# A change to a kernel

A Trainium2 kernel in raw Bass. Each change is traced through the code before it is run; then its result is given, and at the end why.

## The inputs

From the reference program:

~~~python
kernel_name = 'mk_gnn_resnorm_d4_gnn_r8_ad32a9'
~~~

The reference program's inputs, by name, type and shape:

~~~text
x: float32 [6250, 256]
src: int32 [100000]
dst: int32 [100000]
edge_type_8: int32 [100000]
L0_gnn_weight: float32 [8, 256, 256]
L0_gnn_h_bias: float32 [256]
L0_gnn_loop_weight: float32 [256, 256]
L1_gnn_W_l: float32 [256, 256]
L1_gnn_b_l: float32 [256]
L1_gnn_W_r: float32 [256, 256]
L1_gnn_gamma: float32 [256]
L1_gnn_beta: float32 [256]
L2_gnn_W0: float32 [256, 256]
L2_gnn_al0: float32 [4, 64]
L2_gnn_ar0: float32 [4, 64]
L2_gnn_W1: float32 [256, 256]
L2_gnn_al1: float32 [4, 64]
L2_gnn_ar1: float32 [4, 64]
L2_gnn_W2: float32 [256, 256]
L2_gnn_al2: float32 [4, 64]
L2_gnn_ar2: float32 [4, 64]
L3_gnn_W: float32 [256, 256]
~~~

## The kernel

This version passes the check below. Parts that the changes do not touch are left out, as marked.

~~~python
import concourse.bass as bass
from concourse import mybir
from contextlib import ExitStack
FP = mybir.dt.float32
BF = mybir.dt.bfloat16
I32 = mybir.dt.int32
ALU = mybir.AluOpType
ACT = mybir.ActivationFunctionType
AX = mybir.AxisListType
P = 128
N = 6250
E = 100000
D = 256
H = 4
DH = D // H
R = 8
NB = -(-N // P)
NBA = NB + 1
NP = NBA * P
LAST = N - (NB - 1) * P
T = -(-E // P)
# ... lines 22 to 28 stand in the diff
SP_ = SC * P
RT = SC * P
NODST = 7000
NF = 5
BIG = 3.0e38
W4 = D + H
LN_EPS = 1e-5
BN_EPS = 1e-5
L2_EPS = 1e-12
HALF = 0.5 ** 0.5
class Chain:
    def __init__(self, eng, sem, at=0, passed=None):
        self.eng, self.sem, self.at, self.n, self.passed = eng, sem, at, 0, passed
    def link(self, ins, plain=False):
        self.n += 1
        ins.then_inc(self.sem, 1)
        if plain:
            wait_apart(self.eng, self.sem, self.at + self.n, self.passed)
        else:
            self.eng.wait_ge(self.sem, self.at + self.n)
def wait_apart(eng, sem, value, passed):
    eng.wait_ge(sem, value)
    eng.sem_inc(passed, 1)
def build(nc, x, src, dst, etype, w_rel, h_bias, w_loop, w_l, b_l, w_r, gamma, beta,
# ... lines 53 to 55 left out
    def sb(name, shape, dt, c=None):
        return (c or ctx).enter_context(nc.sbuf_tensor(name, shape, dt))
    def sem(name):
        if name not in sems:
            sems[name] = nc.alloc_semaphore(name=name)
        return sems[name]
# ... lines 62 to 70 left out
                    while numbers and numbers[0] == hi + 1:
                        hi = numbers.pop(0)
                    pool.sem_clear(range(lo, hi + 1))
        for s in sems.values():
            nc.release_semaphore(s)
        sems.clear()
    cur = sb("cur", [P, NBA, D], FP)
    agg = sb("agg", [P, NBA, W4], FP)
    row0 = sb("row0", [P, SP_], I32)
# ... lines 80 to 86 stand in the diff
    dinv = sb("dinv", [P, NBA], FP)
    ident = sb("ident", [P, P], FP)
    iota_f = sb("iota_f", [P, P], FP)
    iota_p = sb("iota_p", [P, 1], FP)
    ones = sb("ones", [P, P], FP)
    eps = sb("eps", [P, 1], FP)
    ps = [ctx.enter_context(nc.psum_tensor(f"ps{i}", [P, 512], FP)) for i in range(8)]
    table0 = nc.dram_tensor("table0", (R * NP, D), FP, kind="Internal").ap()
    tables = [nc.dram_tensor(f"table{i}", (NP, W4 if i in (2, 3, 4) else D), FP, kind="Internal").ap()
              for i in range(1, 6)]
    tiles_dram = nc.dram_tensor("tiles_dram", (RT, NF * P), FP, kind="Internal").ap()
    dloc_dram = nc.dram_tensor("dloc_dram", (SP_, P), BF, kind="Internal").ap()
    starts_dram = nc.dram_tensor("starts_dram", (SP_, P), BF, kind="Internal").ap()
    ends_dram = nc.dram_tensor("ends_dram", (SP_, P), BF, kind="Internal").ap()
    x2_dram = nc.dram_tensor("x2_dram", (NBA * P, D), FP, kind="Internal").ap()
    def raw_edges(c):
# ... lines 103 to 108 left out
        m, ld, st, ch_sem = sem("raw_memset"), sem("raw_loaded"), sem("raw_stored"), sem("raw_chain")
# ... lines 110 to 112 left out
        with nc.Block() as block:
            @block.gpsimd
            def _(pool):
# ... lines 116 to 121 left out
                nc.gpsimd.memset(ident[:], 0.0)
# ... lines 123 to 125 left out
                nc.gpsimd.affine_select(out=ident[:], in_=ident[:], compare_op=ALU.not_equal, fill=1.0,
                                        base=0, pattern=[[-1, P]], channel_multiplier=1)
                nc.gpsimd.iota(iota_f[:], [[1, P]], base=0, channel_multiplier=0,
                               allow_small_or_imprecise_dtypes=True)
                nc.gpsimd.iota(iota_p[:], [[0, 1]], base=0, channel_multiplier=1,
# ... lines 131 to 154 left out
        with nc.Block() as block:
            @block.vector
            def _(dve):
                ch = Chain(dve, ch_sem)
# ... lines 159 to 161 left out
                ch.link(nc.vector.scalar_tensor_tensor(out=f[:, :, 2, :], in0=f[:, :, 2, :], scalar=float(NP),
                                                       in1=f[:, :, 1, :], op0=ALU.mult, op1=ALU.add))
# ... lines 164 to 172 left out
    def make_steps(c, f):
# ... lines 174 to 181 left out
        zero = sb("zero", [P, NB], FP, c)
        cum = sb("cum", [P, NB], FP, c)
        cum0 = sb("cum0", [P, NB], FP, c)
        shift = sb("shift", [P, NB], FP, c)
        step = sb("step", [P, SC], FP, c)
        ind = sb("ind", [P, SC, NB], FP, c)
        ind0 = sb("ind0", [P, SC, NB], FP, c)
        blk = sb("blk", [P, SC], FP, c)
        til = sb("til", [P, SC], FP, c)
# ... lines 191 to 196 stand in the diff
        with nc.Block() as block:
            @block.gpsimd
            def _(pool):
                nc.gpsimd.iota(thr[:], [[P, NB]], base=0, channel_multiplier=0,
                               allow_small_or_imprecise_dtypes=True)
                nc.gpsimd.iota(step[:], [[P, SC]], base=0, channel_multiplier=1,
                               allow_small_or_imprecise_dtypes=True)
                nc.gpsimd.memset(zero[:], 0.0).then_inc(a_s, 1)
            @block.vector
            def _(dve):
                ch = Chain(dve, ch_sem)
                dve.wait_ge(a_s, 1)
                nc.vector.tensor_tensor(cmp_hi[:], f[:, 0:CH, 0, P - 1:P].rearrange("p c o -> p o c").to_broadcast([P, NB, CH]),
                                        thr[:].unsqueeze(2).to_broadcast([P, NB, CH]), ALU.is_lt)
                ch.link(nc.vector.tensor_scalar(num[:], thr[:], float(P), None, ALU.add))
                ch.link(nc.vector.tensor_tensor(cmp_lo[:], f[:, 0:CH, 0, 0:1].rearrange("p c o -> p o c").to_broadcast([P, NB, CH]),
                                                num[:].unsqueeze(2).to_broadcast([P, NB, CH]), ALU.is_lt))
                nc.vector.tensor_reduce(cnt[:, 0:NB], cmp_hi[:], op=ALU.add, axis=AX.X)
                ch.link(nc.vector.tensor_reduce(cnt[:, NB:2 * NB], cmp_lo[:], op=ALU.add, axis=AX.X))
                nc.vector.tensor_copy(first[:], zero[:]).then_inc(b_s, 1)
                dve.wait_ge(g_s, 1)
                ch.link(nc.vector.tensor_copy(cnt[:], ps[0][:, 0:2 * NB]))
                ch.link(nc.vector.tensor_copy(first[:], cnt[:, 0:NB]))
                ch.link(nc.vector.tensor_tensor(num[:], cnt[:, NB:2 * NB], first[:], ALU.subtract))
# ... lines 221 to 224 left out
                ch.link(nc.vector.tensor_tensor(num[:], num[:], odd[:], ALU.add))
                ch.link(nc.vector.tensor_tensor_scan(cum[:], num[:], zero[:], 0.0, ALU.add, ALU.add))
                ch.link(nc.vector.tensor_tensor(cum0[:], cum[:], num[:], ALU.subtract))
                ch.link(nc.vector.tensor_tensor(shift[:], first[:], cum0[:], ALU.subtract))
                nc.vector.tensor_tensor(ind[:], cum[:].unsqueeze(1).to_broadcast([P, SC, NB]),
                                        step[:].unsqueeze(2).to_broadcast([P, SC, NB]), ALU.is_le)
                ch.link(nc.vector.tensor_tensor(ind0[:], cum0[:].unsqueeze(1).to_broadcast([P, SC, NB]),
                                                step[:].unsqueeze(2).to_broadcast([P, SC, NB]), ALU.is_le))
                nc.vector.tensor_reduce(blk[:], ind[:], op=ALU.add, axis=AX.X)
                ch.link(nc.vector.tensor_tensor(ind0[:], ind0[:], ind[:], ALU.subtract))
                ch.link(nc.vector.tensor_tensor(ind0[:], ind0[:], shift[:].unsqueeze(1).to_broadcast([P, SC, NB]), ALU.mult))
                ch.link(nc.vector.tensor_reduce(til[:], ind0[:], op=ALU.add, axis=AX.X))
                ch.link(nc.vector.tensor_tensor(til[:], til[:], step[:], ALU.add))
                nc.vector.tensor_scalar(blk128[:], blk[:], float(P), None, ALU.mult)
                nc.vector.tensor_copy(til_i[:], til[:]).then_inc(t_s, 1)
            @block.tensor
            def _(pe):
                pe.wait_ge(b_s, 1)
                nc.tensor.matmul(ps[0][:, 0:2 * NB], ones[:], cnt[:], start=True, stop=True).then_inc(g_s, 1)
        sf = f
        ok = sb("ok", [P, SC, P], FP, c)
        d16 = sb("d16", [P, SC, P], BF, c)
        mrow = sb("mrow", [P, SC, P], FP, c)
        starts16 = sb("starts16", [P, SC, P], BF, c)
        ends16 = sb("ends16", [P, SC, P], BF, c)
        gth, cal, st = tiles_gathered, sem("steps_rows"), sem("steps_stored")
        with nc.Block() as block:
            @block.gpsimd
            def _(pool):
                for k in range(SC):
                    nc.gpsimd.indirect_dma_start(
                        out=sf[:, k, :, :].rearrange("p f e -> p (f e)"), out_offset=None, in_=tiles_dram,
                        in_offset=bass.IndirectOffsetOnAxis(ap=til_i[:, k:k + 1], axis=0)).then_inc(gth, 16)
                pool.wait_ge(gth, 16 * SC)
        ch2 = sem("rows_chain")
        with nc.Block() as block:
            @block.vector
            def _(dve):
                ch = Chain(dve, ch2)
                d = sf[:, :, 0, :]
                ch.link(nc.vector.tensor_tensor(d, d, blk128[:].unsqueeze(2).to_broadcast([P, SC, P]), ALU.subtract))
                ch.link(nc.vector.tensor_scalar(ok[:], d, 0.0, None, ALU.is_ge))
                ch.link(nc.vector.scalar_tensor_tensor(out=ok[:], in0=d, scalar=float(P), in1=ok[:],
                                                       op0=ALU.is_lt, op1=ALU.mult))
                ch.link(nc.vector.scalar_tensor_tensor(out=d, in0=d, scalar=1.0, in1=ok[:], op0=ALU.add, op1=ALU.mult))
                ch.link(nc.vector.tensor_scalar(d, d, -1.0, None, ALU.add))
                nc.vector.tensor_copy(d16[:], d)
                nc.vector.tensor_scalar(mrow[:], ok[:], BIG, -BIG, ALU.mult, ALU.add)
                ch.link(nc.vector.tensor_tensor(sf[:, :, 3, :], sf[:, :, 3, :], ok[:], ALU.mult))
                nc.vector.tensor_tensor(sf[:, :, 4, :], sf[:, :, 4, :], ok[:], ALU.mult)
                ch.link(nc.vector.tensor_tensor(ok[:], ok[:], sf[:, :, 3, :], ALU.subtract))
                ch.link(nc.vector.tensor_scalar(starts16[:], sf[:, :, 3, :], -BIG, None, ALU.mult))
                nc.vector.tensor_scalar(ends16[:], sf[:, :, 4, :], -BIG, None, ALU.mult).then_inc(cal, 1)
# ... lines 278 to 284 left out
        tr, cp = sem("turned"), sem("turned_copied")
        with nc.Block() as block:
            @block.tensor
            def _(pe):
                for k in range(SC):
                    if k:
                        pe.wait_ge(cp, 2 * k)
                    for j, a in enumerate((sf[:, k, 0, :], mrow[:, k, :], sf[:, k, 1, :], sf[:, k, 2, :])):
                        nc.tensor.transpose(ps[j][:, 0:P], a, ident[:]).then_inc(tr, 1)
                    nc.tensor.transpose(ps[4][:, 0:P], ok[:, k, :], ident[:])
                    nc.tensor.transpose(ps[5][0:1, 0:P], blk[:, k:k + 1], ident[:]).then_inc(tr, 1)
            @block.vector
            def _(dve):
                for k in range(SC):
                    col = slice(k * P, (k + 1) * P)
                    dve.wait_ge(tr, 5 * k + 5)
                    nc.vector.tensor_copy(dloc[:, col], ps[0][:, 0:P])
# ... lines 302 to 314 stand in the diff
                ch.link(nc.vector.tensor_copy(pk[:, 0, :], b[:, 0, :]))
                for j in range(1, 4):
                    ch.link(nc.vector.scalar_tensor_tensor(out=pk[:, 0, :], in0=pk[:, j, :], scalar=float(64 << (j - 1)),
                                                           in1=pk[:, 0, :], op0=ALU.mult, op1=ALU.add))
                ch.link(nc.vector.tensor_copy(packed[:], pk[:, 0, :]))
    def pair_blocks(eng, k):
        r = eng.value_load(packed[0:1, bass.ds(k, 1)], min_val=0, max_val=511)
        why = "make_steps numbers the blocks from 0 to NB"
# ... lines 323 to 348 left out
    def gather_batches(pool, rows, width, table, stage, staged, pair_done, base):
        def batch(i, u):
            k = i * NBUF + u
            pool.wait_ge(staged[u], i * 16 + 16)
            for j in range(U):
                if j % 2 == 0:
                    wait_apart(pool, pair_done, k * (U // 2) + (j // 2 + 1), waits_met)
                nc.gpsimd.indirect_dma_start(
                    out=rows[:, u, j, 0:width], out_offset=None, in_=table,
                    in_offset=bass.IndirectOffsetOnAxis(ap=stage[:, u, j:j + 1], axis=0),
                ).then_inc(slot_full[u * U + j], 16)
        each_batch(pool, batch)
    def stage_indices(sp, index, stage, staged, base):
        def batch(i, u, reused=True):
# ... lines 363 to 366 left out
            sp.dma_start(stage[:, u, :], index[:, bass.ds(k * U, U)]).then_inc(staged[u], 16)
# ... lines 368 to 374 left out
    def aggregate(name, table, index, with_deg):
        c = ExitStack()
        width = D + 1 if with_deg else D
        rows = sb(f"rows_{name}", [P, NBUF, U, width], FP, c)
        hot = sb(f"hot_{name}", [P, NBUF, U, P], FP, c)
        stage = sb(f"stage_{name}", [P, NBUF, U], I32, c)
        hot_ready, pair_done, added = sem(f"hot_{name}"), sem(f"pair_{name}"), sem(f"added_{name}")
        staged, ones_set = [sem(f"staged_{name}{u}") for u in range(NBUF)], sem(f"ones_{name}")
# ... lines 383 to 385 left out
        credit = NBUF * U // 2
        with nc.Block() as block:
            @block.gpsimd
            def _(pool):
                if with_deg:
                    nc.gpsimd.memset(rows[:, :, :, D:D + 1], 1.0).then_inc(ones_set, 1)
                nc.gpsimd.memset(hot[:], 0.0).then_inc(pair_done, credit)
                gather_batches(pool, rows, D, table, stage, staged, pair_done, base)
# ... lines 394 to 397 left out
            def _(dve):
                nc.vector.memset(agg[:], 0.0).then_inc(added, U // 2)
                dve.wait_ge(pair_done, credit)
                def early(i, u):
                    k = i * NBUF + u
                    dve.wait_ge(pair_done, (k + 1) * (U // 2))
# ... lines 404 to 407 left out
                def late(i, u):
                    k = i * NBUF + u
                    blocks = pair_blocks(dve, k)
                    for j in range(U // 2):
                        dve.wait_ge(pair_done, k * (U // 2) + (credit + j + 1))
                        dve.wait_ge(added, k * (U // 2) + (U // 2 + j))
                        acc = agg[:, bass.ds(blocks[j], 1), 0:width].rearrange("p o w -> p (o w)")
                        nc.vector.tensor_tensor(acc, acc, ps[j][:, 0:width], ALU.add).then_inc(added, 1)
                ahead(dve, early, late)
            @block.tensor
            def _(pe):
                if with_deg:
                    pe.wait_ge(ones_set, 1)
                def batch(i, u):
                    k = i * NBUF + u
                    pe.wait_ge(hot_ready, k + 1)
                    for j in range(U // 2):
                        pe.wait_ge(added, k * (U // 2) + (j + 1))
                        for s in (2 * j, 2 * j + 1):
                            pe.wait_ge(slot_full[u * U + s], i * 16 + 16 * (base[u] + 1))
                            mm = nc.tensor.matmul(ps[j][:, 0:width], hot[:, u, s, :], rows[:, u, s, :],
                                                  start=s % 2 == 0, stop=s % 2 == 1)
                        mm.then_inc(pair_done, 1)
                each_batch(pe, batch)
        c.close()
    G = 5
    def load(name, pairs, gp=()):
        s = sem(f"load_{name}")
        with nc.Block() as block:
            @block.sync
            def _(sp):
                for out_, in_ in pairs:
                    sp.dma_start(out_, in_).then_inc(s, 16)
                sp.wait_ge(s, 16 * len(pairs))
# ... lines 442 to 451 left out
    def project(name, weights, widths, fill, fill_links, on_act, on_dve, dve_links=0, ob=None, table=None, keep=False):
# ... lines 453 to 455 left out
        filled, turned, xt_ready, mm_done = (sem(f"{q}_{name}") for q in ("filled", "turned", "xt", "mm"))
        taken_a, taken_d, kept, ob_free = (sem(f"{q}_{name}") for q in ("takena", "takend", "kept", "obfree"))
        fch, dch = sem(f"fillchain_{name}"), sem(f"takechain_{name}")
        stored = [sem(f"stored_{name}{u}") for u in range(2)]
# ... lines 460 to 465 left out
        def take(eng, i, u, tiles, taken, links=0):
# ... lines 467 to 475 left out
        with nc.Block() as block:
# ... lines 477 to 487 left out
            def _(act):
                act.sem_inc(turned, 2)
                act.sem_inc(xt_ready, 2)
                act.sem_inc(mm_done, 2 * nt)
                if keep:
                    act.sem_inc(kept, 2)
                if la:
                    act.sem_inc(taken_a, sets * la)
                if ld:
                    act.sem_inc(taken_d, sets * ld)
                if ob is not None:
                    act.sem_inc(ob_free, 2)
# ... lines 500 to 509 left out
            def _(pe):
                def early(i, u):
# ... lines 512 to 514 left out
                    nc.tensor.transpose(pst[u][:, P:2 * P], nb[:, u, P:D], ident[:]).then_inc(turned, 1)
                def late(i, u):
                    pe.wait_ge(xt_ready, i + 3)
                    for n in range(nt):
# ... lines 519 to 522 left out
                        for h in range(2):
                            mm = nc.tensor.matmul(bank(u, n)[:, 0:widths[n]], xt[:, u, h, :],
                                                  weights[:, h, start[n]:start[n] + widths[n]],
                                                  start=h == 0, stop=h == 1)
                        mm.then_inc(mm_done, 1)
                two_ahead(pe, early, late)
            @block.sync
            def _(sp):
                if ob is None:
                    return
                with sp.Fori(0, NBA // 2) as it:
                    for u in range(2):
# ... lines 535 to 541 left out
                        sp.sem_inc(ob_free, 1)
# ... lines 543 to 547 left out
    def each_group(name, links, body, per=1):
        s = sem(f"groups_{name}")
        with nc.Block() as block:
            @block.vector
            def _(dve):
                with dve.Fori(0, NBA // G) as g:
                    ch = Chain(dve, s, g * links, waits_met)
# ... lines 555 to 558 left out
    def row_stats(name, combine, links):
# ... lines 560 to 562 left out
        def body(ch, g):
            combine(ch, g)
            for j in range(G):
                ins = nc.vector.bn_stats(st6[:, j, :], blk1(cur, g * G + j))
            ch.link(ins, plain=True)
            for j in range(G):
                ins = nc.vector.bn_aggr(mv5[:, j, :], st6[:, j, :])
# ... lines 570 to 572 left out
        root, done = sem(f"root_{name}"), sem(f"rstd_{name}")
# ... lines 574 to 591 left out
    def layer0():
# ... lines 593 to 596 left out
        zero = sem("cur_cleared")
# ... lines 598 to 618 left out
    def degrees():
        s = sem("degrees")
# ... lines 621 to 623 left out
        r = sem("deg_rooted")
# ... lines 625 to 652 left out
    def layer1_end():
# ... lines 654 to 674 left out
        root, s, mk = sem("len_root"), sem("len_chain"), sem("mask_made")
# ... lines 676 to 693 left out
        scaled, summed, mean_s = sem("rows_scaled"), sem("mean_summed"), sem("mean_chain")
        with nc.Block() as block:
            @block.vector
            def _(dve):
                with dve.Fori(0, ngr) as g:
                    nc.vector.tensor_tensor(grp(agg, g), grp(agg, g),
                                            ss[:, bass.ds(g * G, G)].unsqueeze(2).to_broadcast([P, G, D]),
                                            ALU.mult).then_inc(scaled, 1)
                dve.wait_ge(summed, 1)
                nc.vector.tensor_scalar(mu[:], ps[0][:, 0:D], 1.0 / N, None, ALU.mult).then_inc(mean_s, 1)
            @block.tensor
            def _(pe):
                def one(i, first, last):
                    return nc.tensor.matmul(ps[0][:, 0:D], ones[:], blk1(agg, i), start=first, stop=last)
                pe.wait_ge(scaled, 1)
                for j in range(G):
                    one(j, j == 0, False)
                with pe.Fori(1, ngr - 1) as g:
                    pe.wait_ge(scaled, g + 1)
                    for j in range(G):
                        one(g * G + j, False, False)
                pe.wait_ge(scaled, ngr)
                for j in range(G):
                    mm = one((ngr - 1) * G + j, False, j == G - 1)
                mm.then_inc(summed, 1)
        cent, sq, sqd, var_s, rt, vch = (sem(q) for q in ("centred", "squared", "sq_summed", "var_summed", "var_root", "var_chain"))
        with nc.Block() as block:
            @block.vector
            def _(dve):
                with dve.Fori(0, ngr) as g:
                    nc.vector.tensor_tensor(grp(agg, g), grp(agg, g), mu[:].unsqueeze(1).to_broadcast([P, G, D]),
                                            ALU.subtract).then_inc(cent, 1)
                ch = Chain(dve, vch)
                dve.wait_ge(var_s, 1)
                ch.link(nc.vector.tensor_scalar(mu[:], ps[0][:, 0:D], 1.0 / N, None, ALU.mult))
                dve.wait_ge(rt, 1)
                ch.link(nc.vector.reciprocal(mu[:], mu[:]))
                ch.link(nc.vector.tensor_tensor(gam[:], gam[:], mu[:], ALU.mult))
            @block.scalar
            def _(act):
                act.sem_inc(sqd, 2)
                with act.Fori(0, ngr // 2) as gg:
                    for u in range(2):
# ... lines 737 to 739 left out
                        nc.scalar.square(tmp[:, u], grp(agg, g)).then_inc(sq, 1)
# ... lines 741 to 743 left out
            def _(pe):
                def group(g, u, first=False, final=False):
                    pe.wait_ge(sq, g + 1)
                    for j in range(G - final):
                        last = final and j == G - 2
                        mm = nc.tensor.matmul(ps[0][:, 0:D], mask[:] if last else ones[:], tmp[:, u, j, :],
                                              start=first and j == 0, stop=last)
                    mm.then_inc(sqd, 1)
                    return mm
# ... lines 753 to 760 left out
                pe.sem_inc(var_s, 1)
        def combine(ch, g):
            t = tmp[:, 0]
            ch.link(nc.vector.tensor_tensor(t, grp(agg, g), gam[:].unsqueeze(1).to_broadcast([P, G, D]), ALU.mult))
            ch.link(nc.vector.tensor_tensor(t, t, bet[:].unsqueeze(1).to_broadcast([P, G, D]), ALU.add))
            ch.link(nc.vector.scalar_tensor_tensor(out=grp(cur, g), in0=t, scalar=0.0, in1=grp(cur, g),
                                                   op0=ALU.max, op1=ALU.add), plain=True)
# ... lines 768 to 770 left out
    er3 = sb("er3", [P, NBA, H, 3], BF)
# ... lines 772 to 774 left out
    def gat_weights(c, n):
# ... lines 776 to 778 left out
        load(f"wg{n}", [(w[:, :, 0:D], w_view(gat_w[n])),
                        (av[:, 0, :], gat_al[n].rearrange("h d -> (h d)").partition_broadcast(P)),
                        (av[:, 1, :], gat_ar[n].rearrange("h d -> (h d)").partition_broadcast(P))])
        s = sem(f"wgchain{n}")
        with nc.Block() as block:
            @block.vector
            def _(dve):
                ch = Chain(dve, s)
                for q in range(2):
                    ch.link(nc.vector.tensor_tensor(t[:], w[:, :, 0:D], av[:, q:q + 1, :].to_broadcast([P, 2, D]), ALU.mult))
                    for k in range(2):
                        ch.link(nc.vector.tensor_reduce(w[:, k, D + q * H:D + (q + 1) * H], heads(t[:, k, :]),
                                                        op=ALU.add, axis=AX.X))
        return w
    def gat_table(c, n, fill, fill_links, table):
        w = gat_weights(c, n)
        ob = sb(f"obg{n}", [P, 2, W4], FP, c)
        def head_rows(ch, i, u, b):
            nc.scalar.copy(heads(ob[:, u, :])[:, :, 0:DH], heads(b[:, 0:D]))
            nc.scalar.copy(heads(ob[:, u, :])[:, :, DH:DH + 1].rearrange("p h o -> p (h o)"), b[:, D:D + H])
            return nc.scalar.copy(er_all[:, bass.ds(i, 1), :].rearrange("p o h -> p (o h)"), b[:, D + H:D + 2 * H])
        project(f"g{n}", w, [D + 2 * H], fill, fill_links, {0: head_rows}, {}, ob=ob, table=rows_of(table), keep=True)
        r = sb(f"er_rest{n}", [P, NBA, H], FP, c)
        s = sem(f"er_chain{n}")
        with nc.Block() as block:
            @block.vector
            def _(dve):
                ch = Chain(dve, s)
                part = lambda q: er3[:, :, :, q:q + 1].rearrange("p b h o -> p b (h o)")
                ch.link(nc.vector.tensor_copy(part(0), er_all[:]))
                ch.link(nc.vector.tensor_tensor(r[:], er_all[:], part(0), ALU.subtract))
                ch.link(nc.vector.tensor_copy(part(1), r[:]))
                ch.link(nc.vector.tensor_tensor(r[:], r[:], part(1), ALU.subtract))
                ch.link(nc.vector.tensor_copy(part(2), r[:]))
# ... lines 813 to 824 stand in the diff
        z = sb(f"z_{name}", [P, 2, U + 1, H], FP, c)
        ex = sb(f"ex_{name}", [P, NBUF, U + 1, H], FP, c)
        am = sb(f"am_{name}", [1, H], FP, c)
# ... lines 828 to 838 stand in the diff
        credit = NBUF * U // 2
# ... lines 840 to 846 stand in the diff
            with eng.Fori(0, full_iters) as i:
                for u in range(NBUF):
                    step(nxt(i, u), (i, u))
            for u in range(left):
                step((full_iters, u + 1) if u + 1 < left else None, (full_iters, u))
        with nc.Block() as block:
            @block.gpsimd
            def _(pool):
                nc.gpsimd.memset(hot[:], 0.0).then_inc(pair_done, credit)
# ... lines 856 to 863 stand in the diff
                        for j in range(U):
                            sp.wait_ge(slot_full[u * U + j], i * 16 + 16 * base[u])
                    sp.dma_start(stage[:, u, :], rows_src[:, bass.ds(k * U, U)]).then_inc(staged[u], 16)
# ... lines 867 to 874 stand in the diff
                    for u in range(NBUF):
                        batch(i, u)
                for u in range(left):
                    batch(full_iters, u)
            @block.vector
            def _(dve):
                nc.vector.memset(agg[:], 0.0).then_inc(added, U // 2)
# ... lines 882 to 892 stand in the diff
                    dve.wait_ge(elt_done, k + 1)
                    nc.vector.tensor_tensor(
# ... lines 895 to 981 stand in the diff
            def _(act):
                act.sem_inc(er_read, 1)
                act.sem_inc(z_ready, 1)
                act.sem_inc(am_ready, NBUF)
                def batch(i, u):
                    k = i * NBUF + u
                    act.wait_ge(z_ready, k + 2)
                    act.wait_ge(am_ready, k + 1)
                    nc.scalar.activation(ex[:, u], z[:, 0], ACT.Exp).then_inc(ex_ready, 1)
# ... lines 991 to 997 stand in the diff
                        if s % 2:
                            ins.then_inc(scaled, 1)
                each_batch(act, batch)
            @block.tensor
            def _(pe):
                def turn(i, u):
                    k = i * NBUF + u
                    pe.wait_ge(el_ready, k + 1)
                    pe.wait_ge(fwd_done, k + 1)
                    for s in range(U):
                        ins = nc.tensor.transpose(el_t[s // HU][0:H, (s % HU) * P:(s % HU + 1) * P], el[:, s, :], ident[:])
# ... lines 1009 to 1018 stand in the diff
                def factor(i, u):
                    k = i * NBUF + u
# ... lines 1021 to 1043 stand in the diff
                    if nx:
                        blocks = pair_blocks(pe, nx[0] * NBUF + nx[1])
                        turn(*nx)
                        er_of_edges(*nx, blocks)
                    if this:
                        factor(*this)
                        sums(*this, (0, 1))
                    if nx:
                        turn_back(*nx)
                    if this:
                        sums(*this, (2, 3))
                both_ends(pe, step)
        c.close()
    def gat_fill(ch, i, nb):
        a = agg[:, bass.ds(i, 1), :].rearrange("p o (h w) -> p (o h) w", h=H)[:, :, 0:DH]
        ch.link(nc.vector.tensor_tensor(heads(nb), a, rden[:, bass.ds(i, 1), :].rearrange("p o h -> p (o h)")
                                        .unsqueeze(2).to_broadcast([P, H, DH]), ALU.mult))
        ch.link(nc.vector.tensor_tensor(nb, nb, blk1(cur, i), ALU.add))
        return nc.vector.tensor_scalar(nb, nb, 0.0, None, ALU.max)
    def weight_sums(n):
        s = sem(f"rden{n}")
        with nc.Block() as block:
            @block.vector
            def _(dve):
                ch = Chain(dve, s)
                den = agg[:].rearrange("p b (h w) -> p b h w", h=H)[:, :, :, DH:DH + 1].rearrange("p b h o -> p b (h o)")
                ch.link(nc.vector.tensor_scalar(rden[:], den, 1e-9, None, ALU.max))
                ch.link(nc.vector.reciprocal(rden[:], rden[:]))
    def layer2():
# ... lines 1073 to 1088 left out
        s = sem("h3_chain")
        def combine(ch, g):
            for j in range(G):
                i = g * G + j
                a = agg[:, bass.ds(i, 1), :].rearrange("p o (h w) -> p (o h) w", h=H)[:, :, 0:DH]
                ch.link(nc.vector.tensor_tensor(heads(t[:]), a, rden[:, bass.ds(i, 1), :].rearrange("p o h -> p (o h)")
                                                .unsqueeze(2).to_broadcast([P, H, DH]), ALU.mult))
                ch.link(nc.vector.scalar_tensor_tensor(out=blk1(cur, i), in0=t[:], scalar=0.0, in1=blk1(cur, i),
                                                       op0=ALU.max, op1=ALU.add), plain=True)
# ... lines 1098 to 1100 left out
    def layer3():
# ... lines 1102 to 1105 left out
        project("l3", w, [D], normalised, 0,
                {0: lambda ch, i, u, b: nc.scalar.mul(ob[:, u, :], b, dinv[:, bass.ds(i, 1)])}, {},
# ... lines 1108 to 1112 left out
        def combine(ch, g):
            ch.link(nc.vector.tensor_tensor(grp(agg, g), grp(agg, g), dinv[:, bass.ds(g * G, G)].unsqueeze(2)
                                            .to_broadcast([P, G, D]), ALU.mult))
            ch.link(nc.vector.tensor_tensor(grp(cur, g), grp(cur, g), grp(agg, g), ALU.add), plain=True)
        row_stats("x4", combine, 2)
    def store_out():
        ready, so = sem("out_ready"), sem("out_stored")
        with nc.Block() as block:
# ... lines 1121 to 1125 left out
            def _(sp):
                with sp.Fori(0, NB - 1) as i:
                    sp.wait_ge(ready, i + 1)
                    sp.dma_start(out[bass.ds(i * P, P), :], blk1(cur, i)).then_inc(so, 16)
# ... lines 1130 to 1176 left out
~~~

## The check

Each version is built for the chip and then run in the instruction-level simulator with its race detector on. The run must end, and the outputs must be finite and agree with the reference within bounds. A version can fail by a data race, a semaphore race, a deadlock, NaN or inf, wrong values, a read of memory that it has not written, or a refusal by the build. The simulator fills memory that was never written with NaN and refuses most reads of bytes that still belong to an earlier tile.

## Change 1, to the kernel above

~~~diff
--- before.py
+++ after.py
@@ -22,7 +22,7 @@
 TAIL = E - (T - 1) * P
 CH = -(-T // P)
 U = 8
-NBUF = 3
+NBUF = 4
 S = -(-(T + NB - 1 + NB) // (2 * U)) * 2 * U
 K = S // U
 SC = -(-(S + U) // P)
@@ -80,7 +80,7 @@
     rows_src = sb("rows_src", [P, SP_], I32)
     dloc = sb("dloc", [P, SP_], FP)
     mneg = sb("mneg", [P, SP_], FP)
-    cont = sb("cont", [1, SP_], FP)
+    cont = sb("cont", [1, SP_ // U], FP)
     packed = sb("packed", [1, K], I32)
     deg = sb("deg", [P, NBA], FP)
     rdeg = sb("rdeg", [P, NBA], FP)
@@ -191,6 +191,7 @@
         til_i = sb("til_i", [P, SC], I32, c)
         blk128 = sb("blk128", [P, SC], FP, c)
         brow = sb("brow", [1, SP_], FP, c)
+        crow = sb("crow", [1, SP_], FP, c)
         pk = sb("pk", [1, 4, K], FP, c)
         a_s, b_s, g_s, t_s = sem("steps_thr"), sem("steps_cmp"), sem("steps_sum"), sem("steps_tiles")
         ch_sem = sem("steps_chain")
@@ -302,13 +303,14 @@
                     nc.vector.tensor_copy(mneg[:, col], ps[1][:, 0:P])
                     nc.vector.tensor_copy(rows_src[:, col], ps[2][:, 0:P])
                     nc.vector.tensor_copy(row0[:, col], ps[3][:, 0:P])
-                    nc.vector.tensor_copy(cont[:, col], ps[4][0:1, 0:P])
+                    nc.vector.tensor_copy(crow[:, col], ps[4][0:1, 0:P])
                     nc.vector.tensor_copy(brow[:, col], ps[5][0:1, 0:P]).then_inc(cp, 2)
         ch3 = sem("pack_chain")
         with nc.Block() as block:
             @block.vector
             def _(dve):
                 ch = Chain(dve, ch3)
+                nc.vector.tensor_copy(cont[:], crow[:].rearrange("o (k u) -> o u k", u=U)[:, 0])
                 b = brow[:, 0:S].rearrange("o (k j u) -> o u j k", j=U // 2, u=2)[:, 0]
                 for j in range(1, 4):
                     ch.link(nc.vector.tensor_tensor(pk[:, j, :], b[:, j, :], b[:, j - 1, :], ALU.subtract))
@@ -813,12 +815,12 @@
     def aggregate_gat(name, table):
         c = ExitStack()
         rows = sb(f"rows_{name}", [P, NBUF, U, W4], FP, c)
-        hot = sb(f"hot_{name}", [P, NBUF, U, P], FP, c)
-        hot_t = sb(f"hott_{name}", [P, NBUF, U * P], BF, c)
-        dst_t = sb(f"dstt_{name}", [P, NBUF, U * P], BF, c)
-        starts = sb(f"starts_{name}", [H, NBUF, U * P], BF, c)
-        ends = sb(f"ends_{name}", [H, NBUF, U * P], BF, c)
-        fwd = sb(f"fwd_{name}", [H, NBUF, U * P], FP, c)
+        hot = sb(f"hot_{name}", [P, 2, U, P], FP, c)
+        hot_t = sb(f"hott_{name}", [P, 2, U * P], BF, c)
+        dst_t = sb(f"dstt_{name}", [P, 2, U * P], BF, c)
+        starts = sb(f"starts_{name}", [H, 2, U * P], BF, c)
+        ends = sb(f"ends_{name}", [H, 2, U * P], BF, c)
+        fwd = sb(f"fwd_{name}", [H, 2, U * P], FP, c)
         back = sb(f"back_{name}", [H, U * P], FP, c)
         el = sb(f"el_{name}", [P, U, H], FP, c)
         er = sb(f"er_{name}", [P, U + 1, H], FP, c)
@@ -828,11 +830,11 @@
         fac = sb(f"fac_{name}", [P, H], FP, c)
         stage = sb(f"stage_{name}", [P, NBUF, U], I32, c)
         names = ("pair", "added", "hot", "hott", "el", "elt", "er", "fwd", "back", "backt", "zr", "ex", "am", "fac",
-                 "rescaled", "scaled", "erread", "zchain", "half")
+                 "rescaled", "scaled", "scaledd", "erread", "zchain", "half")
         (pair_done, added, hot_ready, hott_ready, el_ready, elt_done, er_done, fwd_done, back_done, backt_done, z_ready,
-         ex_ready, am_ready, fac_done, rescaled, scaled, er_read, zch, half) = (sem(f"{q}_{name}") for q in names)
+         ex_ready, am_ready, fac_done, rescaled, scaled, scaled_d, er_read, zch, half) = (sem(f"{q}_{name}") for q in names)
         staged = [sem(f"staged_{name}{u}") for u in range(NBUF)]
-        flags = [sem(f"flags_{name}{u}") for u in range(NBUF)]
+        flags = [sem(f"flags_{name}{u}") for u in range(2)]
         base = list(used)
         for u in range(NBUF):
             used[u] += full_iters + (u < left)
@@ -840,7 +842,7 @@
         el_t = [ps[4], ps[5]]
         er_bank, misc = ps[6], ps[7]
         HU = U // 2
-        back_t = misc[:, 0:(U + 1) * H].rearrange("p (s h) -> p s h", h=H)
+        back_t = misc[:, 0:(U + 2) * H].rearrange("p (s h) -> p s h", h=H)
         fac_bank = misc[:, 64:64 + H]
         def both_ends(eng, step):
             step((0, 0), None)
@@ -856,8 +858,8 @@
                 gather_batches(pool, rows, W4, table, stage, staged, pair_done, base)
             @block.sync
             def _(sp):
-                sp.sem_inc(back_done, NBUF)
-                sp.sem_inc(hott_ready, NBUF)
+                sp.sem_inc(back_done, 2)
+                sp.sem_inc(hott_ready, 2)
                 def batch(i, u, reused=True):
                     k = i * NBUF + u
                     if reused:
@@ -867,8 +869,8 @@
                     sp.wait_ge(hott_ready, k + 1)
                     sp.wait_ge(back_done, k + 1)
                     for to, of, n in ((dst_t, dloc_dram, P), (starts, starts_dram, H), (ends, ends_dram, H)):
-                        sp.dma_start(to[:, u, :], of[bass.ds(k * U, U), :].rearrange("s e -> (s e)")
-                                     .partition_broadcast(n)).then_inc(flags[u], 16)
+                        sp.dma_start(to[:, u % 2, :], of[bass.ds(k * U, U), :].rearrange("s e -> (s e)")
+                                     .partition_broadcast(n)).then_inc(flags[u % 2], 16)
                 for u in range(NBUF):
                     batch(0, u, reused=False)
                 with sp.Fori(1, full_iters) as i:
@@ -882,11 +884,11 @@
                 nc.vector.memset(fwd[:], -BIG).then_inc(fwd_done, 1)
                 dve.wait_ge(pair_done, credit)
                 dve.sem_inc(elt_done, 1)
-                dve.sem_inc(er_done, NBUF)
+                dve.sem_inc(er_done, 2)
                 dve.sem_inc(backt_done, 2)
                 dve.sem_inc(ex_ready, 1)
                 dve.sem_inc(fac_done, 1)
-                def one_hots(i, u):
+                def logit_parts(i, u):
                     k = i * NBUF + u
                     for j in range(U):
                         dve.wait_ge(slot_full[u * U + j], i * 16 + 16 * (base[u] + 1))
@@ -895,87 +897,110 @@
                         el[:], rows[:, u, :, :].rearrange("p s (h w) -> p s h w", h=H)[:, :, :, DH:DH + 1]
                         .rearrange("p s h o -> p s (h o)"),
                         mneg[:, bass.ds(k * U, U)].unsqueeze(2).to_broadcast([P, U, H]), ALU.add).then_inc(el_ready, 1)
-                    dve.wait_ge(flags[u], i * 48 + 48)
+                    dve.wait_ge(flags[u % 2], i * (48 * NBUF // 2) + 48 * (u // 2 + 1))
                     dve.wait_ge(er_done, k + 1)
-                    nc.vector.tensor_scalar(hot_t[:, u, :], dst_t[:, u, :], iota_p[:], None,
+                    nc.vector.tensor_scalar(hot_t[:, u % 2, :], dst_t[:, u % 2, :], iota_p[:], None,
                                             ALU.is_equal).then_inc(hott_ready, 1)
-                    dve.wait_ge(pair_done, (k + 1) * HU)
+                def one_hots(i, u):
+                    k = i * NBUF + u
+                    dve.wait_ge(pair_done, k * HU + (credit - HU))
                     nc.vector.tensor_tensor(
-                        hot[:, u, :, :], iota_f[:].unsqueeze(1).to_broadcast([P, U, P]),
+                        hot[:, u % 2, :, :], iota_f[:].unsqueeze(1).to_broadcast([P, U, P]),
                         dloc[:, bass.ds(k * U, U)].unsqueeze(2).to_broadcast([P, U, P]),
                         ALU.is_equal).then_inc(hot_ready, 1)
                 def forward(i, u):
-                    k = i * NBUF + u
-                    prev = fwd[:, (u - 1) % NBUF, U * P - 1:U * P]
+                    k, v = i * NBUF + u, u % 2
                     dve.wait_ge(elt_done, k + 2)
                     dve.wait_ge(fwd_done, k + 1)
-                    dve.wait_ge(backt_done, k + 1)
-                    nc.vector.tensor_tensor_scan(fwd[:, u, 0:HU * P], starts[:, u, 0:HU * P], el_t[0][0:H, 0:HU * P],
-                                                 prev, ALU.add, ALU.max).then_inc(half, 1)
+                    dve.wait_ge(backt_done, k + 2)
+                    nc.vector.tensor_tensor_scan(fwd[:, v, 0:HU * P], starts[:, v, 0:HU * P], el_t[0][0:H, 0:HU * P],
+                                                 fwd[:, 1 - v, U * P - 1:U * P], ALU.add, ALU.max).then_inc(half, 1)
                     dve.wait_ge(half, k + 1)
-                    nc.vector.tensor_tensor_scan(fwd[:, u, HU * P:], starts[:, u, HU * P:], el_t[1][0:H, 0:HU * P],
-                                                 fwd[:, u, HU * P - 1:HU * P], ALU.add, ALU.max).then_inc(fwd_done, 1)
+                    nc.vector.tensor_tensor_scan(fwd[:, v, HU * P:], starts[:, v, HU * P:], el_t[1][0:H, 0:HU * P],
+                                                 fwd[:, v, HU * P - 1:HU * P], ALU.add, ALU.max).then_inc(fwd_done, 1)
                 def backward(i, u):
-                    k = i * NBUF + u
+                    k, v = i * NBUF + u, u % 2
                     dve.wait_ge(fwd_done, k + 2)
                     dve.wait_ge(backt_done, k + 2)
-                    nc.vector.tensor_tensor_scan(back[:, ::-1], ends[:, u, ::-1], fwd[:, u, ::-1], -BIG,
+                    nc.vector.tensor_tensor_scan(back[:, ::-1], ends[:, v, ::-1], fwd[:, v, ::-1], -BIG,
                                                  ALU.add, ALU.max).then_inc(back_done, 1)
                 def logits(i, u):
                     k = i * NBUF + u
-                    ch = Chain(dve, zch, k * 6)
-                    dve.wait_ge(er_done, k + (NBUF + 1))
-                    ch.link(nc.vector.tensor_reduce(er[:, 0:U, :], er_bank[:, 0:U * H * 3]
+                    ch = Chain(dve, zch, k * 4)
+                    dve.wait_ge(er_done, k + 3)
+                    ch.link(nc.vector.tensor_reduce(er[:], er_bank[:, 0:(U + 1) * H * 3]
                                                     .rearrange("p (s h q) -> p s h q", h=H, q=3), op=ALU.add, axis=AX.X))
-                    ch.link(nc.vector.tensor_copy(er[:, U, :], er[:, 0, :]))
+                    yield
                     dve.wait_ge(ex_ready, k + 1)
                     nc.vector.tensor_tensor(z[:, 0, 0:U, :], el[:], er[:, 0:U, :], ALU.add).then_inc(er_read, 1)
                     dve.wait_ge(backt_done, k + 3)
-                    nc.vector.tensor_tensor(z[:, 0, U, :], back_t[:, U, :], er[:, U, :], ALU.add)
-                    nc.vector.tensor_tensor(z[:, 1, 0:U, :], back_t[:, 0:U, :], er[:, 0:U, :], ALU.add)
-                    ch.link(nc.vector.tensor_tensor(z[:, 1, U, :], back_t[:, 0, :], er[:, U, :], ALU.add))
+                    nc.vector.tensor_tensor(z[:, 1, :, :], back_t[:, 0:U + 1, :], er[:], ALU.add)
+                    nc.vector.tensor_tensor(z[:, 0, U, :], back_t[:, U + 1, :], er[:, U, :], ALU.add).then_inc(zch, 1)
+                    ch.n += 1
+                    yield
+                    dve.wait_ge(zch, ch.at + 2)
                     flat = z[:].rearrange("p a s h -> p (a s h)")
-                    ch.link(nc.vector.scalar_tensor_tensor(out=flat, in0=flat, scalar=0.2, in1=flat, op0=ALU.mult, op1=ALU.max))
-                    ch.link(nc.vector.tensor_tensor(z[:, 0], z[:, 0], z[:, 1], ALU.subtract))
-                    ch.link(nc.vector.tensor_scalar(z[:, 0], z[:, 0], 0.0, None, ALU.min))
-                    dve.sem_inc(z_ready, 1)
-                def rescale(i, u, blocks):
+                    nc.vector.scalar_tensor_tensor(out=flat, in0=flat, scalar=0.2, in1=flat, op0=ALU.mult,
+                                                   op1=ALU.max).then_inc(zch, 1)
+                    yield
+                    dve.wait_ge(zch, ch.at + 3)
+                    nc.vector.tensor_tensor(z[:, 0], z[:, 0], z[:, 1], ALU.subtract).then_inc(zch, 1)
+                    yield
+                    dve.wait_ge(zch, ch.at + 4)
+                    nc.vector.tensor_scalar(z[:, 0], z[:, 0], 0.0, None, ALU.min).then_inc(z_ready, 1)
+                def growth(i, u):
                     k = i * NBUF + u
                     dve.wait_ge(ex_ready, k + 2)
                     dve.wait_ge(fac_done, k + 1)
-                    nc.vector.tensor_scalar(am[:], ex[0:1, u, U, :], -1.0, cont[:, bass.ds(k * U, 1)],
+                    nc.vector.tensor_scalar(am[:], ex[0:1, u, U, :], -1.0, cont[:, bass.ds(k, 1)],
                                             ALU.add, ALU.mult).then_inc(am_ready, 1)
+                def weigh(i, u):
+                    k = i * NBUF + u
+                    for j in range(HU // 2, HU):
+                        a = rows[:, u, 2 * j:2 * j + 2, :].rearrange("p s (h w) -> p (s h) w", h=H)[:, :, 0:DH]
+                        w = ex[:, u, 2 * j:2 * j + 2, :].rearrange("p s h -> p (s h)")
+                        nc.vector.tensor_tensor(a, a, w.unsqueeze(2).to_broadcast([P, 2 * H, DH]),
+                                                ALU.mult).then_inc(scaled_d, 1)
+                def rescale(i, u, blocks):
+                    k = i * NBUF + u
                     dve.wait_ge(fac_done, k + 2)
+                    nc.vector.tensor_scalar(fac[:], fac_bank, 1.0, None, ALU.add).then_inc(rescaled, 1)
                     dve.wait_ge(added, k * HU + HU)
-                    nc.vector.tensor_scalar(fac[:], fac_bank, 1.0, None, ALU.add).then_inc(rescaled, 1)
                     dve.wait_ge(rescaled, k * 2 + 2)
                     acc = agg[:, bass.ds(blocks[0], 1), :].rearrange("p o (h w) -> p (o h) w", h=H)
                     nc.vector.tensor_tensor(acc, acc, fac[:].unsqueeze(2).to_broadcast([P, H, W4 // H]),
                                             ALU.mult).then_inc(rescaled, 1)
-                def accumulate(i, u, blocks, pairs):
-                    k = i * NBUF + u
-                    for j in pairs:
-                        if j == 0:
-                            dve.wait_ge(rescaled, k * 2 + 3)
-                        dve.wait_ge(pair_done, k * HU + (credit + j + 1))
-                        dve.wait_ge(added, k * HU + (HU + j))
-                        acc = agg[:, bass.ds(blocks[j], 1), :].rearrange("p o w -> p (o w)")
-                        nc.vector.tensor_tensor(acc, acc, ps[j][:, 0:W4], ALU.add).then_inc(added, 1)
+                def accumulate(i, u, blocks, j):
+                    k = i * NBUF + u
+                    if j == 0:
+                        dve.wait_ge(rescaled, k * 2 + 3)
+                    dve.wait_ge(pair_done, k * HU + (credit + j + 1))
+                    dve.wait_ge(added, k * HU + (HU + j))
+                    acc = agg[:, bass.ds(blocks[j], 1), :].rearrange("p o w -> p (o w)")
+                    nc.vector.tensor_tensor(acc, acc, ps[j][:, 0:W4], ALU.add).then_inc(added, 1)
                 def step(nx, this):
                     if this:
                         blocks = pair_blocks(dve, this[0] * NBUF + this[1])
                     if nx:
-                        one_hots(*nx)
+                        logit_parts(*nx)
+                    if this:
+                        one_hots(*this)
+                    if nx:
                         forward(*nx)
                     if this:
-                        rescale(*this, blocks)
-                        accumulate(*this, blocks, (0, 1))
+                        growth(*this)
                     if nx:
                         backward(*nx)
                     if this:
-                        accumulate(*this, blocks, (2, 3))
-                    if nx:
-                        logits(*nx)
+                        weigh(*this)
+                    links = logits(*nx) if nx else iter(())
+                    next(links, None)
+                    if this:
+                        rescale(*this, blocks)
+                    for j in range(HU):
+                        next(links, None)
+                        if this:
+                            accumulate(*this, blocks, j)
                 dve.sem_inc(rescaled, 1)
                 both_ends(dve, step)
             @block.scalar
@@ -991,7 +1016,7 @@
                     act.wait_ge(ex_ready, k + 2)
                     by_head = rows[:, u, :, :].rearrange("p s (h w) -> p s h w", h=H)
                     nc.scalar.copy(by_head[:, :, :, DH:DH + 1].rearrange("p s h o -> p s (h o)"), ex[:, u, 0:U, :])
-                    for s in range(U):
+                    for s in range(U // 2):
                         for h in range(H):
                             a = by_head[:, s, h, 0:DH]
                             ins = nc.scalar.mul(a, a, ex[:, u, s, h:h + 1])
@@ -1009,10 +1034,11 @@
                     ins.then_inc(elt_done, 1)
                 def er_of_edges(i, u, blocks):
                     k = i * NBUF + u
-                    pe.wait_ge(hott_ready, k + (NBUF + 1))
+                    pe.wait_ge(hott_ready, k + 3)
                     pe.wait_ge(er_read, k + 1)
-                    for s in range(U):
-                        ins = nc.tensor.matmul(er_bank[:, s * 3 * H:(s + 1) * 3 * H], hot_t[:, u, s * P:(s + 1) * P],
+                    for place, s in enumerate([*range(U), 0]):
+                        ins = nc.tensor.matmul(er_bank[:, place * 3 * H:(place + 1) * 3 * H],
+                                               hot_t[:, u % 2, s * P:(s + 1) * P],
                                                er3[:, bass.ds(blocks[s // 2], 1), :, :].rearrange("p o h q -> p (o h q)"),
                                                start=True, stop=True)
                     ins.then_inc(er_done, 1)
@@ -1021,23 +1047,26 @@
                     pe.wait_ge(am_ready, k + (NBUF + 1))
                     pe.wait_ge(hot_ready, k + 1)
                     pe.wait_ge(rescaled, k * 2 + 1)
-                    nc.tensor.matmul(fac_bank, hot[0:1, u, 0, :], am[:], start=True, stop=True).then_inc(fac_done, 1)
+                    nc.tensor.matmul(fac_bank, hot[0:1, u % 2, 0, :], am[:], start=True, stop=True).then_inc(fac_done, 1)
                 def turn_back(i, u):
                     k = i * NBUF + u
-                    pe.wait_ge(back_done, k + (NBUF + 1))
+                    pe.wait_ge(back_done, k + 3)
                     wait_apart(pe, z_ready, k + 1, waits_met)
-                    for s in range(U):
-                        nc.tensor.transpose(back_t[:, s, :], back[:, s * P:(s + 1) * P], ident[0:H, 0:H])
-                    prev = fwd[:, (u - 1) % NBUF, U * P - 1:U * P]
-                    nc.tensor.matmul(back_t[:, U, :], prev.to_broadcast([H, P]), ident[0:H, 0:H],
+                    for place, s in enumerate([*range(U), 0]):
+                        nc.tensor.transpose(back_t[:, place, :], back[:, s * P:(s + 1) * P], ident[0:H, 0:H])
+                    prev = fwd[:, (u - 1) % 2, U * P - 1:U * P]
+                    nc.tensor.matmul(back_t[:, U + 1, :], prev.to_broadcast([H, P]), ident[0:H, 0:H],
                                      start=True, stop=True).then_inc(backt_done, 1)
                 def sums(i, u, pairs):
                     k = i * NBUF + u
                     for j in pairs:
-                        pe.wait_ge(scaled, k * HU + (j + 1))
+                        if j < HU // 2:
+                            pe.wait_ge(scaled, k * (HU // 2) + (j + 1))
+                        else:
+                            pe.wait_ge(scaled_d, k * (HU // 2) + (j + 1 - HU // 2))
                         pe.wait_ge(added, k * HU + (j + 1))
                         for s in (2 * j, 2 * j + 1):
-                            mm = nc.tensor.matmul(ps[j][:, 0:W4], hot[:, u, s, :], rows[:, u, s, :],
+                            mm = nc.tensor.matmul(ps[j][:, 0:W4], hot[:, u % 2, s, :], rows[:, u, s, :],
                                                   start=s % 2 == 0, stop=s % 2 == 1)
                         mm.then_inc(pair_done, 1)
                 def step(nx, this):
~~~

### Trace

1. Hunks in order.
- `NBUF` 3→4: slots of `rows`, `ex`, `stage`, `credit`, `staged`; also `aggregate`.
- `cont` shrinks to [1, SP_//U]; new `crow` [1, SP_].
- ps[4] is copied to `crow`; a strided copy fills `cont`.
- `hot`, `hot_t`, `dst_t`, `starts`, `ends`, `fwd` get 2 slots; new semaphore `scaled_d`; 2 `flags`.
- `back_t` grows to U+2 places of ps[7].
- SP: credits 2, slot `u % 2`.
- DVE: `er_done` credit 2; `logit_parts`/`one_hots` split; scans on slot v; `logits` a generator; `growth`, `weigh`; new `step` order.
- ACT scales only slots 0..3 of a batch.
- PE: nine er matmuls, nine transposes, `sums` waits on `scaled` or `scaled_d`.

2. Counts. T=782, NB=49, S=880 (879 rounded up to 16), K=110, SC=7, SP_=896. U=8, HU=4, credit=16. K over 4 slots gives 27 full trips and 2 left; `full_iters`, `left` and `nxt` are left out. NBUF is even, so `u % 2` equals k % 2.

3. `cont`. `crow` is written over 7×128=896 columns in one block and read in the next. The view gives 112 columns, matching `cont`; `cont[k]=crow[8k]`, the old index `k*U`. Its reader `growth` is in a later block. The next DVE instruction touches `pk` and `brow` only.

4. PSUM. `back_t` takes 40 columns, below `fac_bank` at 64. `er_bank` takes 9×12=108. Place 8 holds slot 0 again, which replaces the old copy `er[:, U]=er[:, 0]` and the `back_t[:, 0]` term; place 9 holds `prev`. The arithmetic is unchanged.

5. `flags`. Three DMAs give 48 per batch. The wait `i*96 + 48*(u//2+1)`: k=0→48, k=2→96, k=4→144, k=109 (i=27, u=1)→2640=48×55. Can batch k+2 fill batch k's count? SP issues k+2 after `hott_ready >= k+3`, which with credit 2 follows the `hot_t` write of batch k, itself behind the `flags` wait. `back_done >= k+1` means backward(k-2) ended; it waited on `fwd_done`, so `starts` and `ends` are free.

6. `hot_t`. The write waits `er_done >= k+1`: credit 2, er matmuls of k-2 done. PE waits `hott_ready >= k+3`, the write of batch k. Both fit two slots.

7. `hot`. `one_hots` waits `pair_done >= 4k+12`, which is 16+4(k-1): all sums of k-2, the last user of the slot, are done. k=0 needs 12, met by the memset. `factor` of k-2 is covered by the `fac_done` wait in rescale(k-2). `hot_ready >= k+1` in `factor` precedes `sums`.

8. `fwd`. forward(k) overwrites slot k%2. turn_back(k-1) reads `prev` from slot (k-2)%2, the same one. The wait `backt_done >= k+2` with credit 2 is turn_back(k-1) finished, so the raised value is the needed one. On PE turn_back(k-1) is issued a step earlier and needs backward(k-1) and logits(k-2), both earlier on DVE: no cycle. k=0 reads slot 1, set to -BIG by the memset.

9. `logits` chain. Four increments of `zch` per batch: link, z write, leaky step, subtract; base `k*4` matches. There are four yields, so five `next` calls are needed; `step` makes 1+HU=5. `er[:]` is linked before use. The reduce overwrites `er` after the earlier readers, covered by the `zch` waits of logits(k-1). `z` is overwritten after `ex_ready >= k+1`, the exp of k-1. `z_ready` now rides on the last instruction.

10. Cycle check for step(k+1, k). PE: turn, er, factor(k), sums(0,1), turn_back(k+1), sums(2,3). DVE's second part of logits waits `backt_done >= k+4`, turn_back(k+1), which stands behind sums(k,0,1). Those need `scaled` from ACT and `added >= 4k+j+1`, credit 4, the accumulates of k-1. None needs a later DVE instruction. sums(k,2,3) need `weigh(k)`, issued earlier. logit_parts(k+1) needs a gather waiting on pairs of batch k-3. The schedule advances.

11. Bank 7. rescale(k) reads `fac_bank` with a wait on `fac_done` only, and sits between the first and second parts of logits(k+1). In the passing order, rescale(k) stood before backward(k+1), so turn_back(k+1), waiting on `back_done`, came after that read. Now backward(k+1) comes first. turn_back(k+1) waits `back_done >= k+4` and `z_ready >= k+2`; with credit 1 the latter is logits(k), in the previous DVE step. So PE's transposes into `back_t`, ps[7] columns 0..39, partitions 0..127, are unordered with the DVE read of ps[7] columns 64..67. Does sums(k,0,1) close it? It waits on `scaled` and on `added` of batch k-1; neither follows rescale(k). ACT's scaling follows `z_ready`, `am_ready` and `ex_ready` in the printed lines, and none of these follows rescale(k). The Trainium skill, "PSUM — Partial Sum Buffer", states that two engines on one bank and quadrant collide even at disjoint columns. The DVE wait on `backt_done` comes after rescale, too late. This is an unordered pair from k=0.

12. Other side of bank 7. factor(k) writes `fac_bank` after `am_ready`, from growth(k), which follows logits(k) and its `back_t` reads through `zch`. Ordered.

13. `weigh` against `sums`. The ACT copy writes the column DH of every head for all 8 slots of `rows[:, u]`. sums(k,2) and (k,3) wait on `scaled_d`, not on `scaled`, and read the full W4 width of slots 4..7, that column included. PE has already waited on `scaled` in sums(k,0,1); those increments sit on ACT multiplies issued after the copy, and the PSUM page of the Trainium skill gives ScalarE's queue as strict FIFO, so the copy is plausibly covered. `weigh` writes columns 0:DH only, and reads `ex` after growth's `ex_ready >= k+2`. `scaled` counts two per batch (s=1,3), matching `k*2+j+1`.

14. `fac`. The write now precedes the `added` wait; the previous read is covered by `rescaled >= k*2+3` in accumulate. `am` is rewritten after `fac_done >= k+1`.

15. Space. In `aggregate_gat`, `rows` grows 8320 bytes, while `hot` and `fwd` lose 4096 each and the four bf16 tensors 2048 each: a net fall. In `aggregate`, growth is about 12.3 KB less 3136 from `cont`; `cur`, `agg` and the four index rows take 117.5 KB and `rows`+`hot` 49.3 KB. The remaining allocations are left out, so no total is formed.

16. Weighing. Counts and credits agree and no cycle appears. The one open pair is step 11: a DVE read of bank 7 with no semaphore against PE transposes into the same bank, whose earlier ordering the new `step` removed. The bytes are disjoint, so it counts only as a bank conflict. The forecast is a data race of that kind in the first attention aggregation.

Verdict before the run: it fails with a data race (chance of passing: 35 in 100).

### Result

The version failed with a data race.

~~~text
PsumBankConflict: PSUM bank conflict (core 0): DVE READ(ps7) and the earlier PE WRITE(ps7) both use PSUM bank 7, partitions 0-31, and nothing orders them: the earlier instruction is PE instruction #3161 and engine DVE is only synchronized with PE instructions through #3147.
Prior Instruction I-6313 :  PE Matmult out=[dt.float32@ps7_set+36:[[512, 128], [1, 4]]] in=[dt.float32@ident_set:[[128, 4], [1, 4]], dt.float32@fwd_a2_set+1023:[[2048, 4], [0, 128]]] start_tensor_calc=True stop_tensor_calc=True tile_size=(32, 128) tile_position=(0, 0)  update:S[backt_a2]++1
Current Instruction I-5151 : DVE TensorScalarPtr wait:S[fac_a2]>=R[DVE_tmp_5094] out=[dt.float32@fac_a2_set:[[4, 128], [1, 4]]] in=[dt.float32@ps7_set+64:[[512, 128], [1, 4]], 1] op0=AluOpType.add reverse0=False op1=AluOpType.bypass reverse1=False apply_transpose=False is_tensor_scalar_addr=False is_scalar_tensor_tensor=False is_tensor_tensor_scan=False negate_second_output=False  update:S[rescaled_a2]++1
~~~

## Trying a fix

Step 11 found this. DVE I-5151 is rescale's read of `fac_bank`, ps7+64, in `aggregate_gat` a2. PE I-6313, instruction #3161, is turn_back's last matmul at ps7+36; DVE is synchronized only through #3147. `turn_back` needs a wait for the previous batch's `rescaled`.

~~~diff
--- before.py
+++ after.py
@@ -1051,4 +1051,5 @@
                 def turn_back(i, u):
                     k = i * NBUF + u
+                    pe.wait_ge(rescaled, k * 2 + 1)
                     pe.wait_ge(back_done, k + 3)
                     wait_apart(pe, z_ready, k + 1, waits_met)
~~~

With credit 1 and two increments per batch, 2k+1 means that rescale(k-1) has finished; batch 0 needs only the credit. That rescale depends on factor(k-1), earlier on PE, and on `added` from earlier DVE work, so no cycle appears. The next increment follows factor(k), behind this wait, so the semaphore is safe. No space is added. A second, hidden ordering fault in left-out lines or the new schedule is the remaining risk. Chance of passing: 85 in 100.

The patched version passed the check.

The run confirms the missing order: with the one wait added the check passes; the patched version was not run on a chip. The patch cures the fault. The value `k * 2 + 1` also counts the accumulator multiply of the previous `rescale`, one increment past the `fac_bank` read, so `turn_back` can no longer overlap either. Issuing `rescale` before `backward` in the DVE `step`, as before the change, is another place to mend.

## Why change 1 failed

The rule comes from the Trainium skill, "PSUM — Partial Sum Buffer": two engines on one bank and quadrant collide even at disjoint columns. A chip is harmed when the two overlap: status 1004, and reads may return wrong data. Before the change `rescale(*this, blocks)` was issued ahead of `backward(*nx)`, and the `back_done` wait in `turn_back` carried that order to PE.

The trace in hindsight. Step 11 decided it and holds. It named the transposes; the message names the closing matmul, inside the column range that the step gave. The first result settles step 16's doubt: disjoint columns of one bank count as a conflict. It also settles step 15, which formed no total because allocations are left out: the build accepted the space. Step 2 rested on the left-out `full_iters`, `left` and `nxt`. Step 13's "plausibly covered" was an inference from queue order; the patched version keeps those lines and the simulator accepts them; on a chip, not run.

To carry over. When the issue order of one engine's steps is rearranged, list the regions that share a PSUM bank and quadrant and check, for each read or write that moved, which semaphore still orders it against another engine's reads and writes there; an order that came through a neighbouring instruction's increment can be lost with the move.
